# A change to a kernel

A Trainium2 kernel in raw Bass. Each change is traced through the code before it is run; then its result is given, and at the end why.

## The inputs

The reference program's inputs, by name, type and shape:

~~~text
L0_attn_x: float32 [2, 4096, 512]
L0_attn_wq: float32 [512, 512]
L0_attn_wk: float32 [512, 512]
L0_attn_wv: float32 [512, 512]
L0_attn_wo: float32 [512, 512]
L0_attn_wg1: float32 [512, 128]
L0_attn_wg2: float32 [128, 512]
L0_attn_norm_w: float32 [512]
L0_ffn_W_r: float32 [512, 512]
L0_ffn_W_k: float32 [512, 512]
L0_ffn_W_v: float32 [512, 512]
L0_ffn_mu_r: float32 [512]
L0_ffn_mu_k: float32 [512]
L0_c: float32 [2, 512]
L0_wmod: float32 [512, 3072]
~~~

## The kernel

This version passes the check below. Parts that the changes do not touch are left out, as marked.

~~~python
import concourse.bass as bass
from concourse import mybir
from contextlib import ExitStack
F32 = mybir.dt.float32
F32R = mybir.dt.float32r
I32 = mybir.dt.int32
ALU = mybir.AluOpType
ACT = mybir.ActivationFunctionType
P = 128
B, T, E = 2, 4096, 512
H = 4
KT = E // P
TB = 256
NC = TB // P
NB = B * T // TB
# ... lines 16 to 27 left out
def adaln_kernel(nc, x, wq, wk, wv, wo, wg1, wg2, norm_w, W_r, W_k, W_v, mu_r, mu_k, c, wmod, out):
# ... lines 29 to 32 left out
    def at(name, shape, kb, dt=F32):
        return nc.alloc_sbuf_tensor_at(name, shape, dt, offset=base + int(kb * 1024))
    def sem(ctx, name):
        return ctx.enter_context(nc.semaphore(name))
# ... lines 37 to 39 left out
    with ExitStack() as top:
        bank = [top.enter_context(nc.psum_tensor(f"bank{n}", [P, 512], F32)) for n in range(6)]
        lvl2 = top.enter_context(nc.psum_tensor("lvl2", [P, 1024], F32))
# ... lines 43 to 49 left out
        mhalf = at("mhalf", [P, NC], 1.25)
# ... lines 51 to 61 left out
        for name, kt, n, kb in (("q", KT, E, 30), ("k", KT, E, 46), ("v", KT, E, 62), ("o", KT, E, 78),
                                ("g1", KT, P, 94), ("g2", 1, E, 98)):
# ... lines 64 to 74 left out
    for ch in range(NC):
# ... lines 76 to 79 left out
    for ch in range(NC):
# ... lines 81 to 84 left out
def ln_rstd(pool, ln, mhalf, n):
    pool.wait_ge(ln["ve_ready"], n + 1)
    pool.tensor_tensor(out=ln["rs"][:, :], in0=ln["ve"][:, :], in1=mhalf[:, :], op=ALU.pow).then_inc(ln["rstd"], 1)
def ln_apply(dve, ln, n):
    dve.wait_ge(ln["rstd"], n + 1)
    for ch in range(NC):
# ... lines 91 to 93 left out
def fresh(n):
    return n % BPB == 0
# ... lines 96 to 105 left out
def blocks(nc, at, sem, wait, env):
    bank, lbank, ident, mhalf, masks, ident32 = (
        env[n] for n in ("bank", "lbank", "ident", "mhalf", "masks", "ident32"))
    W, gab, scl, sft, xf, x2d, of = (env[n] for n in ("W", "gab", "scl", "sft", "xf", "x2d", "of"))
    ln, xs, xn = (env[n] for n in ("ln", "xs", "xn"))
    mur, muk = (env["vec"][:, (B + n) * KT:(B + n + 1) * KT] for n in (1, 2))
    cT, nw = env["vec"][:, 0:B * KT], env["vec"][:, B * KT:(B + 1) * KT]
    lvl2, wmod, ones = (env[n] for n in ("lvl2", "wmod", "ones"))
    LAST = NB - 1
    SA, CA, GA, SB, CB, GB = range(6)
    MODS = (CA, SA, GA, GB, CB, SB)
    with ExitStack() as ctx:
        mod_raw = {v: at(f"mod_raw{v}", [P, KT, E], kb) for v, kb in ((CA, 78), (SA, 86), (GA, 178), (GB, 186), (CB, 78), (SB, 86))}
        w_raw = {"q": at("raw_q", [P, KT, E], 170), "k": at("raw_k", [P, KT, E], 18), "v": at("raw_v", [P, KT, E], 160),
# ... lines 120 to 132 stand in the diff
        mod_in = [sem(ctx, f"mod_in{n}") for n in range(6)]
        w_in, w_hi, w_lo = ({name: sem(ctx, f"w{name}_{what}") for name in w_raw} for what in ("in", "hi_set", "lo_set"))
        mod_cols, mod_set, gates_sb, mag, sgn, floor, gates_set, diag_set, gates_spread, gab_set = (
            sem(ctx, n) for n in ("mod_cols", "mod_set", "gates_sb", "mag", "sgn", "floor", "gates_set", "diag_set", "gates_spread", "gab_set"))
# ... lines 137 to 139 left out
        hT = [at(f"hT_{part}", [P, KT, TB], 106 + 4 * i, F32R) for i, part in enumerate(("hi", "lo"))]
# ... lines 141 to 146 left out
        V = [at(f"V{n}", [P, NC, E], 142 + 4 * n) for n in range(2)]
        og = [at(f"og{n}", [P, NC, E], 150 + 4 * n) for n in range(2)]
        g1 = [at(f"g1_{part}", [P, TB], 158 + i, F32R) for i, part in enumerate(("hi", "lo"))]
# ... lines 150 to 152 left out
        T = {2: Tot[:, 0:512], 8: TS[:, 0:128], 32: TS[:, 256:288], 64: TS[:, 288:304], 128: TS[:, 304:312]}
# ... lines 154 to 171 left out
        rl = at("rl", [P, KT, TB], 138)
# ... lines 173 to 177 left out
        mm = {n: sem(ctx, f"mm_{n}") for n in ("t1", "q", "k", "v", "g1", "gate", "lvl", "kt", "o", "ds", "t2", "wo",
                                               "fk", "fr", "fv")}
        h_full, q_sig, k_f, v_sb, g1_hi, gate_sb, kt_sb, ogt_hi, merged_act, qf_sb = (
            sem(ctx, n) for n in ("h_full", "q_sig", "k_f", "v_sb", "g1_hi", "gate_sb", "kt_sb", "ogt_hi", "merged_act", "qf_sb"))
        h_hi, q_sb, qodd, f_eq, f_sb, level, merged, g1_lo, ogt_lo, s_mid, s_new, og_sb, sto_s, varo, ve_o, y_sb = (
            sem(ctx, n) for n in ("h_hi", "q_sb", "qodd", "f_eq", "f_sb", "level", "merged", "g1_lo", "ogt_lo",
# ... lines 184 to 189 left out
        relu, ka_hi, h_sb, r_sig, xk_hi, xr_hi = (sem(ctx, n) for n in ("relu", "ka_hi", "h_sb", "r_sig", "xk_hi_s", "xr_hi_s"))
        halo, diff, xk_f, xr_f, xk_lo, xr_lo, sq, ka_lo, rv = (
            sem(ctx, n) for n in ("halo", "diff", "xk_f", "xr_f", "xk_lo_s", "xr_lo_s", "sq", "ka_lo_s", "rv"))
# ... lines 193 to 201 left out
        with nc.Block() as block:
            @block.sync
            def _(sp):
# ... lines 205 to 216 left out
                def rows_in(dst, src, done):
                    sp.dma_start(dst[:, :, :], src.rearrange("(k p) n -> p k n", p=P)).then_inc(done, 16)
                def mod_load(v):
                    rows_in(mod_raw[v], wmod[:, v * E:(v + 1) * E], mod_in[v])
                sp.dma_start(vrows[0:B * KT, :], env["c"].rearrange("b (k p) -> (b k) p", p=P)).then_inc(small_in, 16)
# ... lines 222 to 238 stand in the diff
                for n in range(2 * NB - 1):
                    if n == 0:
                        sp.wait_ge(w_lo["k"], 2)
# ... lines 242 to 245 left out
                    if n == LAST - 1:
                        sp.wait_ge(fw_lo["k"], KT)
                        sp.dma_start(raw["v"][:, :, :], env["W_v"].rearrange("(k p) n -> p k n", p=P)).then_inc(raw_in["v"], 16)
# ... lines 249 to 255 left out
            def _(pool):
                def rstd_o(n):
                    pool.wait_ge(ve_o, n + 1)
                    pool.tensor_tensor(out=rso[:, :], in0=veo[:, :], in1=mhalf[:, :], op=ALU.pow).then_inc(rstdo, 1)
# ... lines 260 to 263 left out
                def gate_b(m, ch):
                    pool.wait_ge(r_sig, 2 * m + ch + 1)
                    if m == 0:
                        pool.wait_ge(gab_set, 4)
                    pool.tensor_tensor(out=r[:, ch, :], in0=r[:, ch, :], in1=gab[:, m // BPB + B, :], op=ALU.mult).then_inc(r_gb, 1)
# ... lines 269 to 300 left out
                pool.memset(ident[:, :], 0.0).then_inc(step_pool, 1)
                pool.memset(mhalf[:, :], -0.5).then_inc(step_pool, 1)
                pool.memset(mean_m[:, :], 1.0 / E).then_inc(step_pool, 1)
                pool.memset(ones[:, :], 1.0).then_inc(step_pool, 1)
                pool.memset(maskf[:, :, :], 1.0).then_inc(step_pool, 1)
                pool.wait_ge(step_pool, 5)
# ... lines 307 to 310 left out
                pool.tensor_tensor(out=nwm[:, :, :], in0=mean_m[:, :].unsqueeze(1).to_broadcast([P, KT, P]),
                                   in1=nw.unsqueeze(2).to_broadcast([P, KT, P]), op=ALU.mult).then_inc(nwm_set, 1)
                for n, m in enumerate(LEVELS[:5]):
                    nb = 64 // m
                    view = maskf[:, n, :].rearrange("p (n m) -> p n m", m=m)
                    pool.affine_select(out=view, in_=view, compare_op=ALU.is_ge, fill=0.0, base=0,
                                       pattern=[[-2 * m, nb], [0, m]], channel_multiplier=1).then_inc(step_pool, 1)
                    pool.wait_ge(step_pool, 6 + 2 * n)
                    pool.affine_select(out=view, in_=view, compare_op=ALU.is_ge, fill=0.0, base=m - 1,
                                       pattern=[[2 * m, nb], [0, m]], channel_multiplier=-1).then_inc(step_pool, 1)
# ... lines 321 to 327 left out
            def _(act):
                def h_affine(n):
                    act.wait_ge(h_lo, n) if n > 0 else None
                    for k in range(KT):
                        if k % 2 == 0:
                            act.wait_ge(mm["t1"], 2 * n + k // 2 + 1)
                        src = bank[5 - 5 * (k // 2)][:, (k % 2) * TB:(k % 2 + 1) * TB]
                        act.activation(hF[:, k, :], src, ACT.Identity, scale=scl[0][:, n // BPB, k:k + 1],
                                       bias=sft[0][:, n // BPB, k:k + 1]).then_inc(h_full, 1)
                def h2_affine(m, banks):
                    act.wait_ge(halo, m + 1)
                    for k in range(KT):
                        if k % 2 == 0:
                            act.wait_ge(mm["t1"], 2 * (NB + m) + k // 2 + 1)
# ... lines 342 to 344 left out
                def q_gate(n, par, pair):
                    act.wait_ge(mm["q"], 2 * n + pair + 1)
                    act.activation(Q[par][:, 4 * pair:4 * pair + 4, :, :],
                                   bank[2 + pair][:, :].rearrange("p (g b t) -> p g b t", b=QB, t=32),
                                   ACT.Sigmoid).then_inc(q_sig, 1)
                def k_and_f(n, par, pair):
                    act.wait_ge(mm["k"], 2 * n + pair + 1)
                    act.activation(K[par][:, 4 * pair:4 * pair + 4, :].rearrange("p g t -> p (g t)"), bank[4 + pair][:, :], ACT.Sigmoid)
                    act.activation(f[:, 4 * pair:4 * pair + 4, :].rearrange("p g t -> p (g t)"), bank[4 + pair][:, :],
                                   ACT.Sigmoid, scale=-1.0).then_inc(k_f, 1)
                def v_copy(n, par, ch):
                    act.wait_ge(mm["v"], 2 * n + ch + 1)
                    act.copy(V[par][:, ch, :], bank[ch][:, :]).then_inc(v_sb, 1)
                def g1_high(n):
                    act.wait_ge(mm["g1"], n + 1)
                    act.copy(g1[0][:, :], bank[2][:, 0:TB]).then_inc(g1_hi, 1)
                def gate(n, par, ch):
                    wait(act, sto_s, 2 * (n - 1))
                    act.wait_ge(mm["gate"], 2 * n + ch + 1)
                    act.activation(og[par][:, ch, :], bank[ch][:, :], ACT.Sigmoid).then_inc(gate_sb, 1)
# ... lines 365 to 367 left out
                def spread_diagonal(n):
                    act.wait_ge(merged, NM * (n + 1))
                    wait(act, mm["o"], 2 * n)
                    for b in range(QB):
                        quad = slice(32 * b, 32 * b + 32)
                        last = act.copy(A[quad, :, quad], A32[quad, :, :])
                    last.then_inc(merged_act, 1)
                def merge_32(n, par):
                    act.wait_ge(mm["lvl"], NL * n + 4)
                    src = level_bank(4, par)[:, 0:G * 16].rearrange("p (g t) -> p g t", t=32)
                    for q in range(2):
                        for o in range(2):
                            tile = slice(64 * q + 32 * o, 64 * q + 32 * o + 32)
                            last = act.copy(A[64 * q:64 * q + 32, o::2, 64 * q + 32:64 * q + 64], src[tile, :, :])
                    last.then_inc(merged_act, 1)
# ... lines 383 to 394 left out
                def weight_high(name):
                    act.wait_ge(raw_in[name], 16)
                    act.wait_ge(mm[{"k": "q", "r": "k", "v": "v"}[name]], 2 * NB)
                    act.copy(F[name][0][:, :, :], raw[name][:, :, :]).then_inc(fw_hi[name], 1)
                def high(m, name):
                    ready, used, part, full, done = ((xk_f, "fk", xk, xk32, xk_hi) if name == "k" else
# ... lines 401 to 405 left out
                    act.copy(part[0][:, :, :], full[:, :, :]).then_inc(done, 1)
                def relu_of(m, pair):
                    act.wait_ge(mm["fk"], 2 * m + pair + 1)
# ... lines 409 to 418 stand in the diff
                    if m == 0:
                        act.wait_ge(fw_lo["v"], KT)
                    act.copy(ka[0][:, 2 * pair:2 * pair + 2, :], rl[:, 2 * pair:2 * pair + 2, :]).then_inc(ka_hi, 1)
                def r_sigmoid(m, ch):
                    act.wait_ge(mm["fr"], 2 * m + ch + 1)
                    wait(act, x3, 2 * m)
                    act.activation(r[:, ch, :], RR[ch][:, :], ACT.Sigmoid).then_inc(r_sig, 1)
                def gate_copy(n, src):
                    act.wait_ge(gates_spread, n + 1)
                    act.copy(gab[:, n, :], src[:, :]).then_inc(gab_set, 1)
                def attention_body(n):
# ... lines 430 to 432 left out
                            ogt_high(n - 1, ch)
                    if n == 0:
# ... lines 435 to 453 stand in the diff
                    q_final(n, par)
# ... lines 455 to 461 stand in the diff
                        gate(n + 1, 1 - par, ch)
# ... lines 463 to 470 stand in the diff
                def crossing():
                    n, par = LAST, LAST % 2
                    ogt_high(n - 1, 0)
                    ogt_high(n - 1, 1)
                    high(0, "k")
# ... lines 476 to 485 stand in the diff
                    merge_64(n, par)
# ... lines 487 to 491 left out
                    high(1, "k")
# ... lines 493 to 501 stand in the diff
                def ffn_body(m):
# ... lines 503 to 509 stand in the diff
                        h2_affine(m + 1, TT)
# ... lines 511 to 515 left out
                def split_high(name, part, of):
                    act.wait_ge(w_in[name], 16)
                    dst, src = W[name][0], w_raw[name]
                    if of == 2:
                        cols = slice(part * E // 2, (part + 1) * E // 2)
                        act.copy(dst[:, :, cols], src[:, :, cols]).then_inc(w_hi[name], 1)
                    else:
# ... lines 523 to 530 stand in the diff
                h_affine(0)
                split_high("q", 0, 2)
# ... lines 533 to 538 left out
                split_high("g1", 0, 1)
                split_high("g2", 0, 1)
                for pair in range(2):
                    k_and_f(0, 0, pair)
# ... lines 543 to 553 stand in the diff
                crossing()
                for m in range(1, NB):
                    ffn_body(m)
            @block.vector
            def _(dve):
                def h_high(n):
                    dve.wait_ge(h_full, 4 * (n + 1))
# ... lines 561 to 564 left out
                def q_silu(n, par, pair):
                    dve.wait_ge(q_sig, 2 * n + pair + 1)
                    dst = Q[par][:, 4 * pair:4 * pair + 4, :, :]
                    dve.scalar_tensor_tensor(out=dst, in0=bank[2 + pair][:, :].rearrange("p (g b t) -> p g b t", b=QB, t=32),
                                             scalar=QSCALE, in1=dst,
                                             op0=ALU.mult, op1=ALU.mult).then_inc(q_sb, 1)
                def f_signed(n, par, pair, eq):
                    dve.wait_ge(k_f, 2 * n + pair + 1)
                    dst = f[:, 4 * pair:4 * pair + 4, :].rearrange("p g t -> p (g t)")
                    wait(dve, f_sb, 2 * n + pair)
                    dve.tensor_scalar(eq, dst, 0.5, 2.0, ALU.is_equal, ALU.mult).then_inc(f_eq, 1)
                    dve.wait_ge(f_eq, 2 * n + pair + 1)
                    dve.scalar_tensor_tensor(out=dst, in0=eq, scalar=-1.0, in1=dst,
                                             op0=ALU.add, op1=ALU.mult).then_inc(f_sb, 1)
                def q_odd(n, par):
                    dve.wait_ge(f_sb, 2 * (n + 1))
                    dve.wait_ge(q_sb, 2 * (n + 1))
                    dve.tensor_tensor(out=Qo[par], in0=Q[par][:, :, :, 1::2],
                                      in1=f[:, :, :].rearrange("p g (b t) -> p g b t", b=QB)[:, :, :, 1::2],
                                      op=ALU.mult).then_inc(qodd, 1)
                def g1_low(n):
                    dve.wait_ge(g1_hi, n + 1)
                    dve.tensor_tensor(out=g1[1][:, :], in0=bank[2][:, 0:TB], in1=g1[0][:, :].bitcast(F32),
                                      op=ALU.subtract).then_inc(g1_lo, 1)
                def ogt_low(n, ch):
                    dve.wait_ge(ogt_hi, 2 * n + ch + 1)
                    dve.tensor_tensor(out=ogT[1][:, ch, :, :].rearrange("p k t -> p (k t)"), in0=bank[ch][:, :],
                                      in1=ogT[0][:, ch, :, :].rearrange("p k t -> p (k t)").bitcast(F32),
                                      op=ALU.subtract).then_inc(ogt_lo, 1)
# ... lines 594 to 600 stand in the diff
                                             in1=gab[:, n // BPB, :],
                                             op0=ALU.mult, op1=ALU.mult).then_inc(y_sb, 1)
                def first_update(n, par):
# ... lines 604 to 609 left out
                    dve.tensor_tensor(out=T[2].rearrange("p (g n) -> p g n", g=G), in0=fe, in1=f[:, :, 1::2], op=ALU.mult
                                      ).then_inc(tabs, 1)
                    dve.tensor_tensor(out=tq[:, :, :, :, 1], in0=Qo[par], in1=fq, op=ALU.mult)
                    dve.tensor_tensor(out=tq[:, :, :, :, 0], in0=tq[:, :, :, :, 0], in1=fq, op=ALU.mult)
                    dve.tensor_tensor(out=tk, in0=tk, in1=f[:, :, 1::2], op=ALU.mult).then_inc(level, 1)
# ... lines 615 to 620 left out
                def neighbours(n, i):
# ... lines 622 to 624 left out
                    dve.tensor_tensor(out=d[:, :, 0:3], in0=t[:, :, 0:3], in1=t[:, :, 1:4], op=ALU.mult).then_inc(tabs, 1)
# ... lines 626 to 634 left out
                def joint(n, i):
# ... lines 636 to 638 left out
                    dve.tensor_tensor(out=d[:, :, 3], in0=d[:, :, 0], in1=t[:, :, 2], op=ALU.mult).then_inc(tabs, 1)
                    dve.tensor_tensor(out=t[:, :, 1], in0=d[:, :, 1], in1=t[:, :, 3], op=ALU.mult).then_inc(tabs, 1)
                    dve.tensor_tensor(out=T[4 * m], in0=d[:, :, 0], in1=d[:, :, 2], op=ALU.mult).then_inc(tabs, 1)
# ... lines 642 to 679 left out
                def level_update(n, par, m, idx):
# ... lines 681 to 698 left out
                    dve.tensor_tensor(out=k, in0=k, in1=t[:, :, 1:2].to_broadcast([P, nb, m]), op=ALU.mult).then_inc(level, 1)
# ... lines 700 to 703 left out
                def diagonal(n, par):
                    dve.wait_ge(mm["lvl"], NL * n + 1)
                    wait(dve, merged_act, 3 * (n - 1) + 1)
                    dve.tensor_tensor(out=A32[:, :, :], in0=near_diagonal(par),
                                      in1=ident32[:, :].unsqueeze(1).to_broadcast([P, G, 32]), op=ALU.mult).then_inc(merged, 1)
# ... lines 709 to 715 left out
                def gated(n, ch):
                    dve.wait_ge(mm["o"], 2 * n + ch + 1)
                    dve.wait_ge(gate_sb, 2 * n + ch + 1)
                    dst = og[n % 2][:, ch, :]
                    dve.tensor_tensor(out=dst, in0=bank[2][:, :], in1=dst, op=ALU.mult).then_inc(og_sb, 1)
# ... lines 721 to 743 left out
                def shift(m, name):
                    if name == "k":
                        dve.wait_ge(h_sb, m + 1)
                        if m == 0:
                            dve.wait_ge(mm["lvl"], NL * LAST)
                            dve.wait_ge(qf_sb, LAST)
                        dve.tensor_tensor(out=dd[:, :, :], in0=h2[:, :, 1:TB + 1], in1=h2[:, :, 0:TB], op=ALU.subtract).then_inc(diff, 1)
                        dve.wait_ge(diff, m + 1)
                        if m == 0:
                            dve.wait_ge(mm["kt"], kept_before(LAST))
                    elif m == 0:
                        dve.wait_ge(mm["o"], 2 * LAST)
                        dve.wait_ge(mm["ds"], kept_before(LAST))
                    dst, mu, s = (xk32, muk, xk_f) if name == "k" else (xr32, mur, xr_f)
                    for k in range(KT):
                        last = dve.scalar_tensor_tensor(out=dst[:, k, :], in0=dd[:, k, :], scalar=mu[:, k:k + 1],
                                                        in1=h2[:, k, 0:TB], op0=ALU.mult, op1=ALU.add)
# ... lines 761 to 767 left out
                def low(m, name):
                    part, full, hi_s, lo_s = (xk, xk32, xk_hi, xk_lo) if name == "k" else (xr, xr32, xr_hi, xr_lo)
                    dve.wait_ge(hi_s, m + 1)
                    dve.tensor_tensor(out=part[1][:, :, :], in0=full[:, :, :], in1=part[0][:, :, :].bitcast(F32),
                                      op=ALU.subtract).then_inc(lo_s, 1)
                def weight_low(name, quarters):
                    hi, lo = F[name]
                    dve.wait_ge(fw_hi[name], 1)
# ... lines 776 to 781 stand in the diff
                                      in1=ka[0][:, 2 * pair:2 * pair + 2, :].bitcast(F32), op=ALU.subtract).then_inc(ka_lo, 1)
                def gated_v(m, ch):
                    dve.wait_ge(mm["fv"], 2 * m + ch + 1)
                    dve.wait_ge(r_gb, 2 * m + ch + 1)
                    dve.tensor_tensor(out=r[:, ch, :], in0=FV[ch][:, :], in1=r[:, ch, :], op=ALU.mult).then_inc(rv, 1)
                def apply_next(n):
                    dve.wait_ge(mm["t1"], 2 * n)
                    ln_apply(dve, ln, n)
                def mod_columns(n, dst, src, place, added):
                    dve.wait_ge(mod_cols, n + 1)
                    view = src[:, place * KT * B:(place + 1) * KT * B].rearrange("p (t b) -> p b t", b=B)
                    dve.tensor_scalar(dst[:, :, :], view, added, None, ALU.add).then_inc(mod_set, 1)
                def second_mods():
                    dve.wait_ge(mod_cols, 6)
                    dve.tensor_scalar(scl[1][:, :, :], bank[1][:, 16:24].rearrange("p (t b) -> p b t", b=B), 1.0, None, ALU.add)
                    dve.tensor_copy(sft[1][:, :, :], bank[1][:, 24:32].rearrange("p (t b) -> p b t", b=B))
                    for v in range(2):
                        last = dve.tensor_copy(graw[:, v * B * KT:(v + 1) * B * KT].rearrange("p (b t) -> p b t", b=B),
                                               bank[1][:, 8 * v:8 * v + 8].rearrange("p (t b) -> p b t", b=B))
                    last.then_inc(gates_sb, 1)
                    dve.wait_ge(gates_sb, 1)
                    dve.scalar_tensor_tensor(out=gmag[:, :], in0=graw[:, :], scalar=-1.0, in1=graw[:, :],
                                             op0=ALU.mult, op1=ALU.max).then_inc(mag, 1)
                    dve.tensor_scalar(gsgn[:, :], graw[:, :], 0.0, 2.0, ALU.is_ge, ALU.mult).then_inc(sgn, 1)
                    dve.wait_ge(mag, 1)
                    dve.tensor_scalar(gmag[:, :], gmag[:, :], FLOOR, None, ALU.max).then_inc(floor, 1)
                    dve.wait_ge(sgn, 1)
# ... lines 809 to 815 stand in the diff
                                                        in1=mean_sb[:, :], op0=ALU.mult, op1=ALU.subtract)
                    last.then_inc(wo_centred, 1)
                def spread_ready(v):
                    dve.wait_ge(gates_set, 1)
                    dve.tensor_tensor(out=diag[v][:, :, :], in0=ident[:, :].unsqueeze(1).to_broadcast([P, B * KT, P]),
                                      in1=gmag[:, v * B * KT:(v + 1) * B * KT].unsqueeze(2).to_broadcast([P, B * KT, P]),
                                      op=ALU.mult).then_inc(diag_set, 1)
                def split_low_o(quarters):
                    dve.wait_ge(w_hi["o"], 1)
                    for k in quarters:
                        dve.tensor_tensor(out=W["o"][1][:, k, :], in0=w_raw["o"][:, k, :], in1=W["o"][0][:, k, :].bitcast(F32),
                                          op=ALU.subtract).then_inc(w_lo["o"], 1)
                def attention_body(n):
# ... lines 829 to 835 left out
                    if n > 0:
                        gated_var(n - 1)
# ... lines 838 to 844 stand in the diff
                    pair_merge(n, par, 0)
                    q_silu(n + 1, 1 - par, 0)
                    joint(n, 1)
                    q_silu(n + 1, 1 - par, 1)
# ... lines 849 to 862 stand in the diff
                    ln_stats(dve, ln, n + 2)
                    level_update(n, par, 64, 5)
                    q_odd(n + 1, 1 - par)
                    ln_var(dve, ln, n + 2)
                    apply_next(n + 2)
                    g1_low(n + 1)
# ... lines 869 to 876 stand in the diff
                        weight_low("r", [0])
                    gated(n, 0)
# ... lines 879 to 884 left out
                    if n == LAST - 1:
# ... lines 886 to 890 left out
                    if n == LAST - 1:
# ... lines 892 to 894 left out
                def crossing():
                    n, par = LAST, LAST % 2
# ... lines 897 to 918 left out
                    level_update(n, par, 32, 4)
                    weight_low("v", [0])
# ... lines 921 to 926 stand in the diff
                    ka_low(0, 0)
                    ka_low(0, 1)
# ... lines 929 to 938 left out
                    ogt_low(n, 0)
                    ln_stats(dve, ln, n + 3)
# ... lines 941 to 946 stand in the diff
                    wo_scale(n, 0, bank[2])
                    wo_scale(n, 1, bank[3])
# ... lines 949 to 954 stand in the diff
                            ln_stats(dve, ln, n + 2)
                    if m + 1 < NB:
# ... lines 957 to 969 left out
                def split_low(name, part, of):
                    dve.wait_ge(w_hi[name], part + 1)
                    hi, lo = W[name]
                    cols = slice(part * E // 2, (part + 1) * E // 2) if of == 2 else slice(0, E)
                    dve.tensor_tensor(out=lo[:, :, cols], in0=w_raw[name][:, :, cols], in1=hi[:, :, cols].bitcast(F32),
                                      op=ALU.subtract).then_inc(w_lo[name], 1)
                dve.wait_ge(vec_turned, 1)
                dve.tensor_copy(env["vec"][:, :], bank[5][:, 0:(B + 3) * KT]).then_inc(vec_sb, 1)
                dve.wait_ge(sig_ready, 1)
                dve.tensor_tensor(out=csil[:, :, :].rearrange("p b k -> p (b k)"), in0=cT, in1=csig[:, :],
                                  op=ALU.mult).then_inc(silu_ready, 1)
# ... lines 981 to 993 left out
                dve.wait_ge(w_hi["g1"], 1)
                dve.tensor_tensor(out=W["g1"][1][:, :, :], in0=w_raw["g1"][:, :, :], in1=W["g1"][0][:, :, :].bitcast(F32),
                                  op=ALU.subtract).then_inc(w_lo["g1"], 1)
# ... lines 997 to 1002 left out
                dve.wait_ge(mm["t1"], 2)
                ln_apply(dve, ln, 1)
                g1_low(0)
                dve.wait_ge(mod_cols, 2)
                dve.memset(A[:, :, :], 0.0)
                dve.wait_ge(step_pool, 5 + 2 * 5)
# ... lines 1009 to 1026 left out
            def _(pe):
# ... lines 1028 to 1032 left out
                def turn_xn(n, banks):
                    pe.wait_ge(ln["xn_ready"], n + 1)
                    for k in range(KT):
# ... lines 1036 to 1038 left out
                        if k % 2:
                            last.then_inc(mm["t1"], 1)
                def t1(n):
                    turn_xn(n, (bank[5], bank[0]))
# ... lines 1043 to 1053 left out
                def gate_rows(ch):
                    product(bank[ch][:, :], lambda a, s: g1[a][:, ch * P:(ch + 1) * P],
                            lambda b, s: W["g2"][b][:, s, :], 1).then_inc(mm["gate"], 1)
# ... lines 1057 to 1061 left out
                def wo_rows(n, ch, dst):
                    pe.wait_ge(ogt_lo, 2 * n + ch + 1)
                    product(dst[:, :], lambda a, s: ogT[a][:, ch, s, :],
                            lambda b, s: W["o"][b][:, s, :], KT).then_inc(mm["wo"], 1)
                def spread_gates(v, b, dst):
                    pe.wait_ge(diag_set, v + 1)
                    pe.matmul(dst[:, :], ones[:, :], diag[v][:, b * KT:(b + 1) * KT, :], start=True, stop=True).then_inc(gates_spread, 1)
                def near_scores(n, par):
# ... lines 1070 to 1072 left out
                    pe.wait_ge(k_f, 2 * (n + 1))
# ... lines 1074 to 1118 left out
                def output(n, par, ch):
                    from_state = ch > 0 or not fresh(n)
# ... lines 1121 to 1144 left out
                def attention_body(n):
                    par = n % 2
# ... lines 1147 to 1155 stand in the diff
                        wait(pe, y_sb, 2 * (n - 1))
                        t2(n - 1, 1 - par, 1)
# ... lines 1158 to 1161 left out
                        pe.wait_ge(mean_copied, 1)
                    pair_product(n, par, 0)
# ... lines 1164 to 1192 stand in the diff
                    g1_rows()
                    if n > 0:
                        pe.wait_ge(s_mid, n)
                        if n == 1:
                            pe.wait_ge(w_lo["o"], KT)
# ... lines 1198 to 1204 stand in the diff
                        turn_keys(n, par, ch)
                    pe.wait_ge(g1_lo, n + 2)
                    for ch in range(NC):
                        pe.wait_ge(v_sb, 2 * (n + 1) + ch + 1)
                        gate_rows(ch)
                    pe.wait_ge(merged_act, 3 * (n + 1))
                    pe.wait_ge(qf_sb, n + 1)
                    if not fresh(n):
                        pe.wait_ge(s_new, state_news(n - 1))
                    pe.wait_ge(v_sb, 2 * (n + 1))
                    pe.wait_ge(g1_lo, n + 2)
                    output(n, par, 0)
# ... lines 1217 to 1223 stand in the diff
                    pe.wait_ge(gate_sb, 2 * (n + 1) + 1)
                    t1(n + 2)
                    if n > 0:
                        pe.wait_ge(gate_sb, 2 * (n + 2))
# ... lines 1228 to 1234 stand in the diff
                def crossing():
                    n, par = LAST, LAST % 2
# ... lines 1237 to 1262 left out
                    pe.wait_ge(relu, 1)
# ... lines 1264 to 1286 left out
                    pe.wait_ge(relu, 2)
# ... lines 1288 to 1292 left out
                def ffn_body(m):
                    if m > 1:
                        pe.wait_ge(xk_lo, m + 1)
                        for d in range(KT):
                            if d % 2 == 0:
                                pe.wait_ge(relu, 2 * (m - 1) + d // 2 + 1)
# ... lines 1299 to 1303 left out
                    for ch in range(NC):
                        pe.wait_ge(r_sig, 2 * (m - 1) + ch + 1)
                        if m == 1:
                            pe.wait_ge(y_sb, 2 * LAST + ch + 1)
# ... lines 1308 to 1312 left out
                def mod_product(n, dst):
                    v = MODS[n]
                    pe.wait_ge(mod_in[v], 16)
                    place = n if n < 2 else n - 2
                    for t in range(KT):
                        col = (place * KT + t) * B
                        for k in range(KT):
                            for b in range(QB):
                                quad = slice(32 * b, 32 * b + 32)
                                last = pe.matmul(dst[quad, col:col + B], mod_raw[v][:, k, t * P + 32 * b:t * P + 32 * b + 32],
                                                 csil[:, :, k], start=(k == 0), stop=(k == KT - 1))
                    last.then_inc(mod_cols, 1)
                pe.wait_ge(const_set, 1)
                pe.wait_ge(small_in, 64)
                count = (B + 3) * KT
                pe.transpose(bank[5][:, 0:count], vrows[:, :], ident[0:count, 0:count]).then_inc(vec_turned, 1)
                pe.wait_ge(silu_ready, 1)
                mod_product(0, lbank[0])
                mod_product(1, lbank[1])
                t1(0)
                pe.wait_ge(h_lo, 1)
                for pair in range(2):
                    pe.wait_ge(w_lo["q"], pair + 1)
                    rows_of("q", pair, 2, "q")
                pe.wait_ge(h_full, 4)
                for pair in range(2):
                    pe.wait_ge(w_lo["k"], pair + 1)
                    rows_of("k", pair, 4, "k")
                pe.wait_ge(w_lo["v"], 1)
                for ch in range(NC):
                    v_rows(ch)
# ... lines 1344 to 1364 stand in the diff
                for m in range(1, NB):
                    ffn_body(m)
# ... lines 1367 to 1369 left out
def kernel(**inputs):
# ... lines 1371 to 1381 left out
    args.append(nc.dram_tensor("out_0", (B, T, E), _mybir.dt.float32, kind="ExternalOutput").ap())
# ... lines 1383 to 1385 left out
~~~

## The check

Each version is built for the chip and then run in the instruction-level simulator with its race detector on. The run must end, and the outputs must be finite and agree with the reference within bounds. A version can fail by a data race, a semaphore race, a deadlock, NaN or inf, wrong values, a read of memory that it has not written, or a refusal by the build. The simulator fills memory that was never written with NaN and refuses most reads of bytes that still belong to an earlier tile.

## Change 1, to the kernel above

~~~diff
--- before.py
+++ after.py
@@ -120,13 +120,12 @@
                  "o": at("raw_o", [P, KT, E], 194), "g1": at("raw_g1", [P, KT, P], 202), "g2": at("raw_g2", [P, 1, E], 204)}
         vrows = at("vrows", [(B + 3) * KT, P], 134)
         csig = at("csig", [P, B * KT], 134.5)
-        csil = at("csil", [P, B, KT], 1.46875)
+        csil = at("csil", [P, B, KT], 134.625)
         mean_m = at("mean_m", [P, P], 135)
         maskf = at("maskf", [P, 5, 64], 136)
         mean_sb = at("mean_sb", [P, E], 146)
         nwm = at("nwm", [P, KT, P], 148)
-        diag = [at(f"diag{n}", [P, B * KT, P], kb) for n, kb in enumerate((178, 202))]
-        warm = at("warm", [P, 1], 207.4375)
+        diag = [at(f"diag{n}", [P, B * KT, P], kb) for n, kb in enumerate((154, 186))]
         graw, gmag, gsgn = (at(name, [P, 2 * B * KT], 207.21875 + n / 16) for n, name in enumerate(("graw", "gmag", "gsgn")))
         small_in, vec_turned, vec_sb, sig_ready, silu_ready, const_set, step_pool = (
             sem(ctx, n) for n in ("small_in", "vec_turned", "vec_sb", "sig_ready", "silu_ready", "const_set", "step_pool"))
@@ -222,17 +221,11 @@
                 sp.dma_start(vrows[(B + 1) * KT:(B + 2) * KT, :], env["mu_r"].rearrange("(k p) -> k p", p=P)).then_inc(small_in, 16)
                 ln_load(sp, ln, xf, 0)
                 mod_load(CA)
-                mod_load(SA)
-                rows_in(w_raw["q"], env["wq"], w_in["q"])
                 rows_in(w_raw["k"], env["wk"], w_in["k"])
                 sp.wait_ge(mod_cols, 1)
                 rows_in(w_raw["v"], env["wv"], w_in["v"])
-                rows_in(w_raw["g1"], env["wg1"], w_in["g1"])
-                rows_in(w_raw["g2"], env["wg2"], w_in["g2"])
                 ln_load(sp, ln, xf, 1)
-                rows_in(w_raw["o"], env["wo"], w_in["o"])
                 mod_load(GA)
-                mod_load(GB)
                 mod_load(CB)
                 sp.wait_ge(mod_cols, 2)
                 mod_load(SB)
@@ -409,10 +402,6 @@
                     wait(act, ka_lo, 2 * m)
                     act.activation(rl[:, 2 * pair:2 * pair + 2, :].rearrange("p k t -> p (k t)"), KK[pair][:, :],
                                    ACT.Relu).then_inc(relu, 1)
-                def square(m, pair):
-                    part = rl[:, 2 * pair:2 * pair + 2, :].rearrange("p k t -> p (k t)")
-                    act.wait_ge(relu, 2 * m + pair + 1)
-                    act.activation(part, part, ACT.Square).then_inc(sq, 1)
                 def ka_high(m, pair):
                     act.wait_ge(sq, 2 * m + pair + 1)
                     wait(act, mm["fv"], 2 * m)
@@ -435,19 +424,20 @@
                         act.wait_ge(w_lo["v"], 1)
                     for pair in range(2):
                         q_gate(n + 1, 1 - par, pair)
+                    if n == 0:
+                        gate_copy(0, bank[0])
+                        gate_copy(1, bank[1])
                     k_and_f(n + 1, 1 - par, 0)
-                    if n == LAST - 1:
-                        weight_high("k")
-                    k_and_f(n + 1, 1 - par, 1)
-                    if n in (1, 2):
-                        gate_copy(n + 1, bank[1])
-                    v_copy(n + 1, 1 - par, 0)
-                    spread_diagonal(n)
-                    merge_32(n, par)
                     if n == 0:
                         act.wait_ge(wo_centred, 1)
                         act.wait_ge(mod_cols, 6)
                         act.copy(W["o"][0][:, :, :], w_raw["o"][:, :, :]).then_inc(w_hi["o"], 1)
+                    if n == LAST - 1:
+                        weight_high("k")
+                    k_and_f(n + 1, 1 - par, 1)
+                    v_copy(n + 1, 1 - par, 0)
+                    spread_diagonal(n)
+                    merge_32(n, par)
                     if n == LAST - 1:
                         weight_high("r")
                     v_copy(n + 1, 1 - par, 1)
@@ -455,7 +445,7 @@
                     merge_64(n, par)
                     g1_high(n + 1)
                     if n == 0:
-                        gate_copy(0, bank[3])
+                        gate_copy(2, bank[3])
                     for ch in range(chunks_kept(n)):
                         keys_turned(n, ch)
                     for ch in range(NC):
@@ -463,8 +453,8 @@
                     if n + 2 < NB:
                         h_affine(n + 2)
                     if n == 0:
-                        gate_copy(1, bank[1])
-                    if n == 2:
+                        gate_copy(3, bank[1])
+                        act.wait_ge(w_lo["o"], KT)
                         for name in "kr":
                             act.dma_start(raw[name][:, :, :], env["W_" + name].rearrange("(k p) n -> p k n", p=P)
                                           ).then_inc(raw_in[name], 16)
@@ -476,10 +466,8 @@
                     weight_high("v")
                     high(0, "r")
                     relu_of(0, 0)
-                    square(0, 0)
                     spread_diagonal(n)
                     relu_of(0, 1)
-                    square(0, 1)
                     merge_32(n, par)
                     q_final(n, par)
                     r_sigmoid(0, 0)
@@ -493,9 +481,7 @@
                     ogt_high(n, 0)
                     high(1, "r")
                     relu_of(1, 0)
-                    square(1, 0)
                     relu_of(1, 1)
-                    square(1, 1)
                     ogt_high(n, 1)
                     ka_high(1, 0)
                     ka_high(1, 1)
@@ -503,7 +489,6 @@
                     if m > 1:
                         for pair in range(2):
                             relu_of(m, pair)
-                            square(m, pair)
                         for pair in range(2):
                             ka_high(m, pair)
                     if m + 1 < NB:
@@ -523,8 +508,10 @@
                         act.copy(dst[:, :, :], src[:, :, :]).then_inc(w_hi[name], 1)
                 act.dma_start(vrows[B * KT:(B + 1) * KT, :], env["norm_w"].rearrange("(k p) -> k p", p=P)).then_inc(small_in, 16)
                 act.dma_start(vrows[(B + 2) * KT:(B + 3) * KT, :], env["mu_k"].rearrange("(k p) -> k p", p=P)).then_inc(small_in, 16)
-                act.wait_ge(step_pool, 2)
-                act.activation(warm[:, :], mhalf[:, 0:1], ACT.Sigmoid)
+                act.dma_start(mod_raw[SA][:, :, :], wmod[:, SA * E:(SA + 1) * E].rearrange("(k p) n -> p k n", p=P)).then_inc(mod_in[SA], 16)
+                for name in ("q", "g1", "g2", "o"):
+                    act.dma_start(w_raw[name][:, :, :], env["w" + name].rearrange("(k p) n -> p k n", p=P)).then_inc(w_in[name], 16)
+                act.dma_start(mod_raw[GB][:, :, :], wmod[:, GB * E:(GB + 1) * E].rearrange("(k p) n -> p k n", p=P)).then_inc(mod_in[GB], 16)
                 act.wait_ge(vec_sb, 1)
                 act.activation(csig[:, :], cT, ACT.Sigmoid).then_inc(sig_ready, 1)
                 act.wait_ge(mod_set, 2)
@@ -543,11 +530,11 @@
                 for ch in range(NC):
                     v_copy(0, 0, ch)
                 g1_high(0)
-                h_affine(1)
                 for ch in range(NC):
                     gate(0, 0, ch)
                 act.wait_ge(mean_ready, 1)
                 act.copy(mean_sb[:, :], lbank[0][:, :]).then_inc(mean_copied, 1)
+                h_affine(1)
                 for n in range(LAST):
                     attention_body(n)
                 h2_affine(0, (bank[5], bank[0]))
@@ -594,7 +581,7 @@
                 def wo_scale(n, ch, src):
                     dve.wait_ge(mm["wo"], 2 * n + ch + 1)
                     dve.wait_ge(rstdo, n + 1)
-                    if n == 0:
+                    if n == 0 or fresh(n):
                         dve.wait_ge(gab_set, 2)
                     wait(dve, x2_sb, 2 * (n - 1) + ch + 1)
                     dve.scalar_tensor_tensor(out=y[:, ch, :], in0=src[:, :], scalar=rso[:, ch:ch + 1],
@@ -776,6 +763,10 @@
                     for k in quarters:
                         dve.tensor_tensor(out=lo[:, k, :], in0=raw[name][:, k, :], in1=hi[:, k, :].bitcast(F32),
                                           op=ALU.subtract).then_inc(fw_lo[name], 1)
+                def square(m, pair):
+                    part = rl[:, 2 * pair:2 * pair + 2, :]
+                    dve.wait_ge(relu, 2 * m + pair + 1)
+                    dve.tensor_tensor(out=part, in0=part, in1=part, op=ALU.mult).then_inc(sq, 1)
                 def ka_low(m, pair):
                     dve.wait_ge(ka_hi, 2 * m + pair + 1)
                     dve.tensor_tensor(out=ka[1][:, 2 * pair:2 * pair + 2, :], in0=rl[:, 2 * pair:2 * pair + 2, :],
@@ -809,7 +800,6 @@
                     dve.wait_ge(floor, 1)
                     dve.scalar_tensor_tensor(out=gmag[:, :], in0=gsgn[:, :], scalar=-1.0, in1=gmag[:, :],
                                              op0=ALU.add, op1=ALU.mult).then_inc(gates_set, 1)
-                def centre_wo():
                     dve.wait_ge(mean_copied, 1)
                     for k in range(KT):
                         last = dve.scalar_tensor_tensor(out=w_raw["o"][:, k, :], in0=w_raw["o"][:, k, :], scalar=nw[:, k:k + 1],
@@ -838,7 +828,8 @@
                         ogt_low(n - 1, 0)
                         ogt_low(n - 1, 1)
                     else:
-                        centre_wo()
+                        second_mods()
+                        spread_ready(0)
                     neighbours(n, 1)
                     pair_update(n, par, 0)
                     variants(n, par, 1)
@@ -849,14 +840,14 @@
                     pair_update(n, par, 1)
                     pair_merge(n, par, 1)
                     if n == 0:
-                        dve.wait_ge(mod_cols, 6)
-                        second_mods()
-                        spread_ready(0)
+                        spread_ready(1)
                     dve.wait_ge(mm["t1"], 2 * (n + 2))
                     f_signed(n + 1, 1 - par, 0, xn[:, 0, :])
                     if n == LAST - 1:
                         weight_low("k", [0])
                     level_update(n, par, 32, 4)
+                    if n == 0:
+                        split_low_o([0])
                     f_signed(n + 1, 1 - par, 1, xn[:, 0, :])
                     if n == LAST - 1:
                         weight_low("k", [1])
@@ -869,8 +860,7 @@
                     if n == LAST - 1:
                         weight_low("k", [2, 3])
                     if n == 0:
-                        split_low_o(range(KT))
-                        spread_ready(1)
+                        split_low_o([1, 2, 3])
                     if n > 0:
                         wo_scale(n - 1, 0, bank[3])
                     if n == LAST - 1:
@@ -921,6 +911,8 @@
                     ln_stats(dve, ln, n + 2)
                     level_update(n, par, 64, 5)
                     ln_var(dve, ln, n + 2)
+                    square(0, 0)
+                    square(0, 1)
                     weight_low("v", [1, 2, 3])
                     apply_next(n + 2)
                     gated(n, 0)
@@ -941,6 +933,8 @@
                     ln_var(dve, ln, n + 3)
                     low(1, "r")
                     apply_next(n + 3)
+                    square(1, 0)
+                    square(1, 1)
                     ogt_low(n, 1)
                     ka_low(1, 0)
                     ka_low(1, 1)
@@ -949,6 +943,8 @@
                 def ffn_body(m):
                     n = NB + m
                     if m > 1:
+                        for pair in range(2):
+                            square(m, pair)
                         for pair in range(2):
                             ka_low(m, pair)
                         if m + 2 < NB:
@@ -1147,9 +1143,10 @@
                     near_scores(n, par)
                     if n == 0:
                         pe.wait_ge(gate_sb, 2)
-                        mod_product(2, bank[1])
+                        for i in range(2, 6):
+                            mod_product(i, bank[1])
                     if n == 1:
-                        pe.wait_ge(gab_set, 2)
+                        pe.wait_ge(gab_set, 4)
                     if n > 0:
                         pe.wait_ge(h_full, 4 * (n + 2))
                         t2(n - 1, 1 - par, 0)
@@ -1164,29 +1161,22 @@
                     wait(pe, s_mid, n)
                     rows_of("q", 1, 2, "q")
                     if n == 0:
-                        mod_product(3, bank[1])
+                        pe.wait_ge(h_full, 8)
+                        spread_gates(0, 0, bank[0])
+                        spread_gates(0, 1, bank[1])
                     if n > 0:
                         pe.wait_ge(s_new, state_news(n - 1))
                         pe.wait_ge(kt_sb, kept_before(n))
                     rows_of("k", 0, 4, "k")
-                    if n == 0:
-                        mod_product(4, bank[1])
                     pair_product(n, par, 1)
                     pe.wait_ge(h_full, 4 * (n + 2))
                     rows_of("k", 1, 4, "k")
-                    if n == 0:
-                        mod_product(5, bank[1])
-                    if n in (1, 2):
-                        pe.wait_ge(ogt_lo, 2 * n)
-                        spread_gates(1, n - 1, bank[1])
                     pe.wait_ge(gate_sb, 2 * (n + 1))
                     wait(pe, ogt_lo, 2 * n)
+                    if n == 0:
+                        pe.wait_ge(gab_set, 2)
                     v_rows(0)
                     level_product(n, par, 4)
-                    if n == 0:
-                        pe.wait_ge(diag_set, 1)
-                    if n in (1, 2):
-                        pe.wait_ge(gab_set, n + 2)
                     v_rows(1)
                     level_product(n, par, 5)
                     pe.wait_ge(q_sb, 2 * (n + 2))
@@ -1198,7 +1188,7 @@
                         wo_rows(n - 1, 0, bank[3])
                     else:
                         pe.wait_ge(q_sb, 2 * (n + 2))
-                        spread_gates(0, 0, bank[3])
+                        spread_gates(1, 0, bank[3])
                     pe.wait_ge(level, NU * (n + 1))
                     pe.wait_ge(k_f, 2 * (n + 2))
                     for ch in range(chunks_kept(n)):
@@ -1217,7 +1207,7 @@
                     if n > 0:
                         pe.wait_ge(y_sb, 2 * (n - 1) + 1)
                     else:
-                        pe.wait_ge(gab_set, 1)
+                        pe.wait_ge(gab_set, 3)
                     for ch in range(chunks_kept(n)):
                         state_step(n, par, ch)
                     pe.wait_ge(kt_sb, kept(n, chunks_kept(n) - 1))
@@ -1228,7 +1218,7 @@
                         wo_rows(n - 1, 1, bank[1])
                     else:
                         pe.wait_ge(gate_sb, 2 * (n + 2))
-                        spread_gates(0, 1, bank[1])
+                        spread_gates(1, 1, bank[1])
                     pe.wait_ge(s_mid, n + 1)
                     pe.wait_ge(og_sb, 2 * n + 1)
                     output(n, par, 1)
@@ -1344,21 +1334,20 @@
                 pe.wait_ge(q_sb, 1)
                 pe.wait_ge(w_lo["g1"], 1)
                 g1_rows()
-                pe.wait_ge(k_f, 2)
-                pe.wait_ge(v_sb, 1)
-                t1(1)
+                pe.wait_ge(g1_lo, 1)
+                pe.wait_ge(w_lo["g2"], 1)
+                pe.wait_ge(v_sb, 2)
+                for ch in range(NC):
+                    gate_rows(ch)
                 pe.wait_ge(mod_set, 2)
                 pe.wait_ge(nwm_set, 1)
                 pe.wait_ge(w_in["o"], 16)
                 for k in range(KT):
                     last = pe.matmul(lbank[0][:, :], nwm[:, k, :], w_raw["o"][:, k, :], start=(k == 0), stop=(k == KT - 1))
                 last.then_inc(mean_ready, 1)
-                pe.wait_ge(g1_lo, 1)
-                pe.wait_ge(w_lo["g2"], 1)
-                pe.wait_ge(v_sb, 2)
-                pe.wait_ge(h_full, 8)
-                for ch in range(NC):
-                    gate_rows(ch)
+                pe.wait_ge(k_f, 2)
+                pe.wait_ge(gate_sb, 1)
+                t1(1)
                 for n in range(LAST):
                     attention_body(n)
                 crossing()
~~~

### Trace

1. Hunks in order.
- Tiles: `csil` moves from 1.46875 to 134.625 KiB, `diag` from (178, 202) to (154, 186), and `warm` goes.
- sync: loads of SA, q, g1, g2, o and GB leave this queue.
- scalar: `square` goes. `gate_copy` becomes 0 and 1 after `q_gate`, 2 on `bank[3]`, 3 on `bank[1]`. The `W["o"][0]` copy moves earlier, the W_k/W_r loads move from n==2 to n==0, the removed loads arrive here, and `h_affine(1)` follows the gates and the mean copy.
- vector: a new `square`, `centre_wo` folded into `second_mods`, `spread_ready` and `split_low_o` moved, and an extra `gab_set` case in `wo_scale`.
- tensor: mod products 2 to 5 are grouped, gate spreads and their waits move, and `t1(1)` follows the gate and mean products.

2. New addresses. `csil` is 2·4·4 = 32 bytes, at 134.625 to 134.65625. `vrows` ends at 134.5 and `csig` at 134.53125, while `mean_m` starts at 135, so these do not meet. Could a later tile cover `csil` before `mod_product(5)` reads it? The tiles of lines 141 to 177 are mostly left out. The printed ones near it are `hT` (106 to 114), `rl` (138) and `V` (142 up), and none covers 134.625. This stays a risk, not a fault.

3. `diag[0]` is 8·128·4 = 4 KiB, at 154 to 158, exactly `og[1]`. First writer of `og[1]` after `spread_ready(0)`: `gate(1, 1, ch)`, behind `act.wait_ge(mm["gate"], 2 * n + ch + 1)`, that is 3 and 4. Those gate products follow both `spread_gates(0, ...)` on TensorE. The Trainium skill's TensorE page says matmuls start and complete in program order, so the reads of `diag[0]` are over.

4. `diag[1]` at 186 to 190 lies on `mod_raw[GB]`. `spread_ready(1)` follows `dve.wait_ge(mod_cols, 6)` on the same queue, and the fourth increment already ended the GB reads. Could the earlier W_k/W_r loads overwrite `diag[1]` or `w_raw["o"]`? The offsets of `raw` are left out. The issuing queue first passes `gate_copy(3, bank[1])`, which waits for `gates_spread` 4, then `act.wait_ge(w_lo["o"], KT)`, so both tiles are finished with.

5. Moved loads. `small_in` still gets four increments, 64. `mod_in` is one semaphore per v and `w_in` one per name, each with one load, so no wait can be met by another load. Targets are 86, 170, 202, 204, 194 and 186 KiB, printed as distinct initial tiles. SB onto SA still follows `sp.wait_ge(mod_cols, 2)`, and CB onto CA follows `mod_cols` 1. o, g1 and g2 lose their place behind `mod_cols` 1, but no printed earlier user of 194 to 206 needs it.

6. Setup order. TensorE writes gates into `bank[0]` and `bank[1]` after `v_sb` 2, so the V copies have read both. `t1(1)` then writes `bank[5]` and `bank[0]`, behind `k_f` 2 and `gate_sb` 1, which are their last readers. Can the two queues block each other? ScalarE runs `g1_high(0)`, `gate(0,0,0)`, `gate(0,0,1)`, the mean copy, then `h_affine(1)`. TensorE supplies gate products, mean, then `t1(1)`, in the same order. `g1_low(0)` precedes the body on VectorE and needs only `t1` count 2 before it. It drains.

7. Trip n=0, mods. After `near_scores`, `pe.wait_ge(gate_sb, 2)` frees `bank[1]`, and products 2 to 5 fill columns 0 to 31 by `place = n - 2`. They raise `mod_cols` to 6. `second_mods` reads 16:24, 24:32 and 0:16: the same columns as before. `mean_copied` comes from ScalarE before its body, so VectorE's wait there ends. Within that function the chain `gates_sb`, `mag`, `floor`, `sgn`, `gates_set` survives.

8. Trip n=0, first spread. `pe.wait_ge(h_full, 8)` ends `h_affine(1)`'s reads of `bank[0]`. `spread_gates` waits for `diag_set` 1, issued by VectorE after its reads of `bank[1]`. Does the wait cycle? VectorE needs only `mod_cols` 6, already queued ahead on TensorE. ScalarE's `gate_copy(0, bank[0])` follows two `q_gate` calls whose q products precede the spreads. Then `pe.wait_ge(gab_set, 2)` holds `v_rows(0)` and `v_rows(1)` until both copies have read. No cycle.

9. Rest of n=0. ScalarE copies `W["o"][0]` after `k_and_f(1,1,0)`. `wo_centred` comes from `second_mods`, and `mod_cols` 6 frees 78 to 94 KiB. `split_low_o([0])` waits for `w_hi["o"]`, which needs `k_f` work that waits on the gate copies only; slices [0] and [1,2,3] give `w_lo["o"]` 4 = KT. The mean tile at 146 lies on `V[1]`, and `wo_centred` now stands ahead of `v_copy(1, 1, 0)` on ScalarE.

10. Second spread. (1,0) goes to `bank[3]`, copied as gab 2 after `g1_high(1)`; TensorE waits for `gab_set` 3 before `state_step`. (1,1) follows `gate_sb` 4, and gab 3 is copied after `h_affine(2)`, whose `t1(2)` was issued earlier. At n==1 the wait for `gab_set` 4 covers reuse of `bank[1]`. Spread order (0,0),(0,1),(1,0),(1,1) matches gab 0 to 3, so `gab[:, n // BPB, :]` and `gab[:, m // BPB + B, :]` read the right rows.

11. `square` on VectorE: one F32 SBUF tile as `in0`, `in1` and output, a legal elementwise multiply. It waits for `relu` 2m+pair+1, and the counts of `sq` match `ka_high`. `ka_low` comes later on the same queue behind `ka_hi`, and `relu_of` of the next m waits for `ka_lo`. For m=0, `relu_of(0, 1)` precedes `merge_32` and `ka_high`, so VectorE does not wait on something behind `sq`. For m=1, both relus precede `ogt_high(n, 1)`, and both squares precede `ogt_low(n, 1)`: consistent. For m=2 to the last, squares lead `ka_low`. TensorE's positions in the crossing are partly left out; the printed waits on `relu` 1 and 2 form no loop with `square`.

12. Weighing. No printed line shows a race, a cycle or a wrong row. The riskiest new accesses are `csil` at 134.625, with neighbouring tiles partly unseen, and `diag[0]` over `og[1]`, closed by `act.wait_ge(mm["gate"], 2 * n + ch + 1)`. The forecast is a pass, with an overlap race at `csil` as the main alternative.

Verdict before the run: it passes the check (chance of passing: 73 in 100).

### Result

The version passed the check. It also gave the right result on a Trainium2 chip.

## Why change 1 passed

A near version deadlocked:

~~~text
DeadlockException: Deadlock detected!
simulate(): machine quiescent with 20 timeline(s) still parked — deadlock:
  core 0 I-11358: parked on SemWait { wait: SyncWait { sync_type: semaphore, id: 224, ant_name: Some("x_set"), wait_mode: sem_ge_imm, wait_value: Some(4), wait_reg: None }, receive_overhead_ns: 12 }
  core 0 I-1213: parked on SemWait { wait: SyncWait { sync_type: semaphore, id: 135, ant_name: Some("wo_lo_set"), wait_mode: sem_ge_imm, wait_value: Some(4), wait_reg: None }, receive_overhead_ns: 4 }
[cut]
~~~

From that version to this one:

~~~diff
--- before.py
+++ after.py
@@ -847,4 +847,6 @@
                         weight_low("k", [0])
                     level_update(n, par, 32, 4)
+                    if n == 0:
+                        split_low_o([0])
                     f_signed(n + 1, 1 - par, 1, xn[:, 0, :])
                     if n == LAST - 1:
~~~

Each quarter split in `split_low_o` raises `w_lo["o"]` once, and no other printed call raises it. At n == 0 the change replaces `split_low_o(range(KT))` with `split_low_o([0])` and `split_low_o([1, 2, 3])`. Both must be present: 1 + 3 = 4 = KT.

Two readers need all four: the new `act.wait_ge(w_lo["o"], KT)` after `gate_copy(3, bank[1])`, and `pe.wait_ge(w_lo["o"], KT)` at n == 1.

The near version lacks `split_low_o([0])`, so the count stops at 3. Its message shows an instruction parked on `wo_lo_set`, which is `w_lo["o"]` by the name pattern, with `wait_value: Some(4)`. The message does not name the engine, and neither wait could end. By the printed order ScalarE's is the one reached: TensorE's stands behind `wait(pe, ogt_lo, 2 * n)` at n == 1, which needs `ogt_high(0, ch)` from the ScalarE trip after the parked wait. The `x_set` wait for 4 is likely a consequence, since its code is left out.

With the line present the call itself can finish. It needs `w_hi["o"]`, raised on ScalarE after `k_and_f(1, 1, 0)` and the waits for `wo_centred` and `mod_cols` 6, all supplied without `w_lo["o"]` in the printed code.

The deciding rule comes from code and message: a semaphore wait ends only if the increments issued reach its value. The same hang on a chip was not run.

The trace in hindsight. Step 9 decided the point that the near version exposes: "slices [0] and [1,2,3] give `w_lo["o"]` 4 = KT".

Three claims of "only" are false, without effect on the outcome:
- Step 6, "needs only `t1` count 2 before it": `ln_apply(dve, ln, 1)` also waits for `rstd` 2, and `g1_low(0)` for `g1_hi` 1.
- Step 8, "VectorE needs only `mod_cols` 6": `second_mods` also waits for `mean_copied` 1.
- Step 9, "waits on the gate copies only": `k_and_f(1, 1, 0)` waits for `mm["k"]` 3, and the copy after it for `wo_centred` and `mod_cols` 6.

Steps 2, 4 and 11 met left-out lines. The passing run settles the `csil` overlap doubt for the simulator; the chip run gave the right result.

To carry over. When one call that raises a semaphore per slice is divided into several calls, add up the slices over all of them and compare the total with every wait on that semaphore, including waits the change adds on other engines.
